# A change to a kernel

A Trainium2 kernel in raw Bass. Each change is traced through the code before it is run; then its result is given, and at the end why.

## The inputs

From the reference program:

~~~python
kernel_name = 'mk_conv_preact_d2_conv_nchw256_746050'
_drawn_inputs = setup_inputs
def setup_inputs(seed: int = 0):
    np.random.seed(seed)
    _w = jnp.asarray
    def _rec_inputs():
        import jax
        import jax.numpy as jnp
        _gk = jax.random.key(seed)
        x = -0.000125 + 0.9999 * jax.random.normal(jax.random.fold_in(_gk, 1), (8, 256, 128, 128), jnp.float32)
        return x
    x = _rec_inputs()
    def _L0_conv_setup():
        import jax, jax.numpy as jnp
        import numpy as np
        FC, FH, FW, CS = (8, 2, 2, 8)
        key = jax.random.key(seed)
        ks = jax.random.split(key, 6)
        n, c, h, w = (8, 256, 128, 128)
        hd = 256
        return {'x': jax.random.normal(ks[0], (n, c, h, w), dtype=jnp.float32), 'Wp': jax.random.normal(ks[1], (2 * hd, c), dtype=jnp.float32) * 0.05, 'bp': jax.random.normal(ks[2], (2 * hd,), dtype=jnp.float32) * 0.05, 'Wm': jax.random.normal(ks[3], (c, hd), dtype=jnp.float32) * 0.05, 'bm': jax.random.normal(ks[4], (c,), dtype=jnp.float32) * 0.05, 'alpha': jnp.ones((1,), jnp.float32), 'beta': jnp.zeros((1,), jnp.float32)}
    _L0_conv_all = _L0_conv_setup()
    _L0_conv_in = {k: v for k, v in _L0_conv_all.items() if k in ('Wp', 'bp', 'Wm', 'bm', 'alpha', 'beta', )}
    del _L0_conv_all
    def _L1_conv_setup():
        import jax, jax.numpy as jnp
        import numpy as np
        import math
        DCT_H = 64
        DCT_W = 64
        CHANNEL = 256
        REDUCTION = 16
        def _dct_basis(L, POS):
            f = np.arange(L)[:, None].astype(np.float64)
            p = np.arange(POS)[None, :].astype(np.float64)
            b = np.cos(np.pi * f * (p + 0.5) / POS) / math.sqrt(POS)
            b[1:] *= math.sqrt(2.0)
            return b
        def _dct_filters(h, w):
            L = h
            bh = _dct_basis(L, h)
            bw = _dct_basis(L, w)
            filt = np.einsum('lh,lw->lhw', bh, bw)
            return jnp.asarray(filt, dtype=jnp.float32)
        key = jax.random.key(seed)
        k1, k2, k3 = jax.random.split(key, 3)
        N, C, H, W = (32, CHANNEL, DCT_H, DCT_W)
        Cr = C // REDUCTION
        x = jax.random.normal(k1, (N, C, H, W), dtype=jnp.float32)
        w1 = jax.random.normal(k2, (Cr, C), dtype=jnp.float32) * (1.0 / math.sqrt(C))
        w2 = jax.random.normal(k3, (C, Cr), dtype=jnp.float32) * (1.0 / math.sqrt(Cr))
        return {'x': x, 'w1': w1, 'w2': w2}
    _L1_conv_all = _L1_conv_setup()
    _L1_conv_in = {k: v for k, v in _L1_conv_all.items() if k in ('w1', 'w2', )}
    del _L1_conv_all
    return {
        "x": x,
        "L0_conv_Wp": _L0_conv_in["Wp"],
        "L0_conv_bp": _L0_conv_in["bp"],
        "L0_conv_Wm": _L0_conv_in["Wm"],
        "L0_conv_bm": _L0_conv_in["bm"],
        "L0_conv_alpha": _L0_conv_in["alpha"],
        "L0_conv_beta": _L0_conv_in["beta"],
        "L1_conv_w1": _L1_conv_in["w1"],
        "L1_conv_w2": _L1_conv_in["w2"],
    }
def setup_inputs(seed=0):
    import zlib
    import numpy as np
    out = dict(_drawn_inputs(seed))
    spreads = {}
    factors = {'L1_conv_w1': 4.734, 'L1_conv_w2': 4.346}
    for name, (base, spread) in spreads.items():
        noise = np.random.default_rng([zlib.crc32(name.encode()), seed]).standard_normal(out[name].shape)
        drawn = base * np.exp(spread * noise) if base else spread * noise
        out[name] = jnp.asarray(drawn.astype(out[name].dtype))
    for name, factor in factors.items():
        out[name] = (out[name] * factor).astype(out[name].dtype)
    return out
~~~

## The kernel

This version passes the check below. Parts that the changes do not touch are left out, as marked.

~~~python
from contextlib import ExitStack
import concourse.bass as bass
from concourse import mybir
F32 = mybir.dt.float32
F32R = mybir.dt.float32r
BF16 = mybir.dt.bfloat16
ALU = mybir.AluOpType
ACT = mybir.ActivationFunctionType
AX = mybir.AxisListType
P = 128
HEADS = 8
CH = 32
CENTRES = 64
CS = 8
EPS = 1e-5
NORM2_MIN = 1e-24
LN_SCALE = 2.0 ** 20
LN2 = 0.6931471805599453
GATHER = 21
MIX = 22
ADD = 23
AHEAD = 4
SLOTS = 32
# ... lines 24 to 26 left out
SIGS = 24
def upto(index, each=1):
    return max(0, each * (index + 1))
def cluster_block(nc, x, wp_t, bp_col, bv_diag, wm_t, bm_col, alpha, beta, w1_t, w2_t, first_centre, out):
    N, C, H, W = x.shape
    K = C // P
    RH, RW = H // 2, W // 2
    ROWS = 4
    PX = ROWS * RW
    TILES = PX // P
    GROUPS = RH // ROWS
    PER = 4 * GROUPS
    NG = N * PER
    KT = HEADS // 2
# ... lines 41 to 47 stand in the diff
    BLOCKS = H // CS
    STEPS = NG + ADD + 8
    xf = x.rearrange("n (k p) h w -> n p k h w", p=P)
    xb = x.rearrange("n (k p) h w -> n p k (h w)", p=P)
    of = out.rearrange("n (k p) h w -> n p k h w", p=P)
    tmp = nc.dram_tensor("mixed", (NG, P, K * PX), F32, kind="Internal").ap()
    def place(G):
        n, r, g = G // PER, G // GROUPS % 4, G % GROUPS
# ... lines 56 to 61 stand in the diff
            for c in range(UNITS):
                if i == (2 + c * 44 // UNITS if n == 1 else PER * (n - 1) - 15 + c * 60 // UNITS):
                    found.append((n, c))
        return found
    def fold_at(i):
        return [(n, i - (PER * n - 16)) for n in range(1, N) if 0 <= i - (PER * n - 16) < 16]
    def gate_at(i):
        return [(n, i - (PER * n + PER + ADD - 1)) for n in range(N) if 0 <= i - (PER * n + PER + ADD - 1) < 7]
    SCALE0 = PER + ADD + 8
    def scale_at(i):
        return [(n, (i - PER * n - SCALE0) // 2) for n in range(N - 1)
                if 0 <= i - PER * n - SCALE0 < 2 * BANDS and (i - PER * n - SCALE0) % 2 == 0]
    ctx = ExitStack()
    with ctx:
        def sb(name, shape, dt=F32):
            return ctx.enter_context(nc.sbuf_tensor(name, shape, dt))
        def sem(name):
            return ctx.enter_context(nc.semaphore(name))
        def sems(name, count):
            return [sem(f"{name}{i}") for i in range(count)]
        xr = sb("xr", [P, SLOTS, K, PX])
        xh = sb("xh", [P, 2, K, PX], F32R)
        xl = sb("xl", [P, 2, K, PX], F32R)
        yh = sb("yh", [P, M, PX], F32R)
        yl = sb("yl", [P, M, PX], F32R)
        ysq = sb("ysq", [P, M, PX])
        hot = sb("hot", [P, 2, TILES, HS], BF16)
        hot_t = sb("hot_t", [P, HOTS, KT, PX], BF16)
        mv = sb("mv", [P, SIGS, TILES, HEADS])
# ... lines 91 to 97 stand in the diff
        zero = sb("zero", [P, KT * AGG], BF16)
        gath = sb("gath", [P, TILES * HEADS * CH])
        dsq = sb("dsq", [P, M, PX])
        dh = sb("dh", [P, M, PX], F32R)
# ... lines 102 to 104 left out
        wph = sb("wph", [P, K, 2 * C], F32R)
        wpl = sb("wpl", [P, K, 2 * C], F32R)
        wmh = sb("wmh", [P, M, C], F32R)
        wml = sb("wml", [P, M, C], F32R)
# ... lines 109 to 115 stand in the diff
        pool4 = sb("pool4", [P, K, BANDS, BLOCKS])
        usum = sb("usum", [P, K, BANDS])
        pl = sb("pl", [P, K, 4 * CENTRES])
# ... lines 119 to 124 stand in the diff
        bvd0 = sb("bvd0", [P, KT, CH])
        bvd = sb("bvd", [P, 2, KT, CH])
        bpf = sb("bpf", [P, 2, M])
        st1 = sb("st1", [P, M, 2 * GROUPS, 6])
        st4 = sb("st4", [P, 4, M, 2])
        st2 = sb("st2", [P, 2, M, 2])
        diag = sb("diag", [P, K, W])
        fin = sb("fin", [P, 2, 2, K, PX])
        ones = sb("ones", [P, 1])
        ident = sb("ident", [P, P])
        identb = sb("identb", [P, P], BF16)
        gsum = sb("gsum", [P, P])
        hsum = sb("hsum", [P, HPM, CH])
# ... lines 138 to 142 left out
        alpha_s, beta_s, s0_s, keep_s = cols[:, 4:5], cols[:, 5:6], cols[:, 6:7], cols[:, 7:8]
        nbeta, lnbias = cols[:, 10:11], cols[:, 11:12]
# ... lines 145 to 155 left out
        scale = [small[:, 60 + 4 * b:62 + 4 * b] for b in range(2)]
        offset = [small[:, 62 + 4 * b:64 + 4 * b] for b in range(2)]
        bank = [ctx.enter_context(nc.psum_tensor(f"bank{i}", [P, 512], F32)) for i in range(8)]
        y_ps = bank[0][:, :].rearrange("p (m f) -> p m f", m=M)
# ... lines 160 to 165 stand in the diff
        o_ps = bank[7][:, :].rearrange("p (m f) -> p m f", m=M)
        f_ps = bank[4]
        s_const = sem("const_loaded")
        s_zero = sem("cleared")
# ... lines 170 to 172 left out
        s_x = sems("x_loaded", 8)
        s_chunk = sems("chunk_loaded", CHUNKS)
        s_pooled = sem("chunk_pooled")
        s_squared = sem("chunk_squared")
        s_xh = sem("x_high")
        s_xl = sem("x_low")
        s_yp = sem("projected")
        s_yh = sem("y_high")
        s_yl = sem("y_low")
        s_sq = sem("y_squared")
        s_sim = sems("similar", TILES)
        s_rk = sem("ranked")
        s_hot = sems("one_hot", TILES)
        s_v = sem("values")
        s_vs = sem("values_scaled")
        s_n2 = sem("norms")
        s_nc = sem("norms_guarded")
        s_rn = sem("norms_inverted")
        s_z = sem("argument")
        s_ez = sem("exponential")
        s_mv = sem("similarity")
# ... lines 194 to 197 left out
        s_v3 = sem("values_part3")
        s_agg = sem("aggregated")
        s_tread = sem("aggregate_read")
        s_tab = sem("table_ready")
        s_g = sem("gathered")
        s_d = sem("weighted")
        s_dt = sem("weighted_transposed")
        s_dh = sem("weighted_high")
        s_dl = sem("weighted_low")
        s_o = sem("mixed_up")
        s_res = sem("added")
        s_bn = sem("row_statistics")
        s_tmp = sems("mixed_stored", 4)
        s_sums = sem("channel_sums")
        s_squares = sem("channel_squares")
        s_pl = sem("pooled_blocks")
        s_rstdn = sem("rstd_refined")
# ... lines 215 to 220 stand in the diff
        s_fr = sem("chain_read")
        s_var = sem("variance")
        s_rstd = sem("rstd_estimated")
        s_ws = sem("weights_scaled")
        s_wph = sem("weights_high")
        s_wpl = sem("weights_low")
# ... lines 227 to 229 left out
        s_gsum = sem("image_sums")
# ... lines 231 to 234 left out
        s_ab = sem("scale_ready")
        s_fin = sems("band_loaded", 2)
        s_scaled = sem("band_scaled")
# ... lines 238 to 254 left out
        def _(sp):
            for dst, src in ((bp_s, bp_col), (bm_s, bm_col), (alpha_s, alpha), (beta_s, beta), (s0_s, first_centre),
# ... lines 257 to 259 left out
                sp.dma_start(dst, src).then_inc(s_const, 16)
            def load_chunk(u):
                n, c = u // UNITS, u % UNITS
                k, b = c % K, c // K
                sp.wait_ge(s_squared, upto(u - CHUNKS))
                sp.dma_start(chunk[:, u % CHUNKS], xb[n, :, k, b * ROWS * W:(b + 1) * ROWS * W]
                             ).then_inc(s_chunk[u % CHUNKS], 16)
            def load_x(G):
                n, fh, fw, g = place(G)
                row, col = fh * RH + g * ROWS, fw * RW
                sp.wait_ge(s_x[G % 8], upto(G // 8 - 1, 16 * K))
# ... lines 271 to 276 stand in the diff
            def store_mixed(J):
                sp.wait_ge(s_res, upto(J))
                sp.wait_ge(s_tmp[J % 4], upto(J // 4 - 1, 16))
                sp.dma_start(tmp[J], xr[:, J % SLOTS].rearrange("p k f -> p (k f)")).then_inc(s_tmp[J % 4], 16)
            def transpose_hot(G):
                sp.wait_ge(s_g, upto(G - HOTS))
                sp.wait_ge(s_te[G % 4], upto(G // 4 - 1, 16 * TILES))
                for t in range(TILES):
                    sp.wait_ge(s_hot[t], upto(G))
                    sp.dma_start_transpose(hot_t[:, G % HOTS, :, t * P:(t + 1) * P], hot[:, G % 2, t]
                                           ).then_inc(s_te[G % 4], 16)
            def band_groups(n, b):
                fh, g = b // GROUPS, b % GROUPS
                first = n * PER + fh * 2 * GROUPS + g
                return first, first + GROUPS
            def load_band(q, n, b, before):
                sp.wait_ge(s_out[q % 2], upto(before // 2, 16 * 2 * K))
                for f, G in enumerate(band_groups(n, b)):
                    sp.wait_ge(s_tmp[G % 4], upto(G // 4, 16))
                    sp.dma_start(fin[:, q % 2, f].rearrange("p k f -> p (k f)"), tmp[G]).then_inc(s_fin[q % 2], 16)
            def store_band(q, n, b, halves):
                for f in range(2):
                    for k in range(K):
                        sp.dma_start(of[n, :, k, b * ROWS:(b + 1) * ROWS, f * RW:(f + 1) * RW],
                                     halves[f][:, k].rearrange("p (r c) -> p r c", c=RW)).then_inc(s_out[q % 2], 16)
# ... lines 302 to 339 left out
        def _(pool):
# ... lines 341 to 400 left out
            def normalised(n, part):
# ... lines 402 to 412 left out
                if part == 2:
                    pool.drain()
                    pool.tensor_tensor(flat, flat, csq[:, :], ALU.mult).then_inc(s_cen, 1)
# ... lines 416 to 425 left out
            def table_part(R, part):
# ... lines 427 to 429 left out
                if part < 2:
                    pool.drain()
                    for j, h in enumerate(halves):
                        pool.tensor_tensor(aggf[h], aggf[h], tab[h, R % 2, part, :, j, :], ALU.subtract)
                return op
# ... lines 435 to 441 stand in the diff
                pool.drain()
                pool.tensor_tensor(aggf[:, :, :], aggf[:, :, :], bvd[:, n % 2], ALU.add)
                pool.wait_ge(s_g, upto((R - 1) * GROUPS - 1))
                table_part(R, 0)
# ... lines 446 to 450 left out
            def image_sums(n):
                pool.wait_ge(s_gsum, upto(n))
# ... lines 453 to 481 left out
            def gate_scale(n):
# ... lines 483 to 492 left out
                pool.drain().then_inc(s_ab, 1)
# ... lines 494 to 503 left out
            for part in range(3):
                normalised(0, part)
            centres_low(0)
            for i in range(STEPS):
                G0, G2, G3, J1 = i, i - 2, i - 3, i - GATHER
# ... lines 509 to 514 stand in the diff
                    if link == 2:
                        read("fold", n, 0)
                        variance(gst1, var1, tm1, s_var)
                    if link == 4:
# ... lines 519 to 546 left out
                if on(G0):
                    pool.wait_ge(s_xh, upto(G0))
                    pool.tensor_tensor(xl[:, G0 % 2], xr[:, G0 % SLOTS], xh[:, G0 % 2].bitcast(F32),
                                       ALU.subtract).then_inc(s_xl, 1)
# ... lines 551 to 564 stand in the diff
                if on(J1):
                    pool.wait_ge(s_dh, upto(J1))
                    pool.wait_ge(s_o, upto(J1 - 1))
                    pool.tensor_tensor(dl[:, :, :], dsq[:, :, :], dh[:, :, :].bitcast(F32),
                                       ALU.subtract).then_inc(s_dl, 1)
        @block.scalar
        def _(act):
# ... lines 572 to 575 left out
            nc.scalar.activation(wmh[:, :, :], ws[:, :, 0:C], ACT.Copy).then_inc(s_wm, 1)
            def square_chunk(n, c):
                k, b, u = c % K, c // K, n * UNITS + c
                act.wait_ge(s_pooled, upto(u))
                nc.scalar.activation(chunk[:, u % CHUNKS], chunk[:, u % CHUNKS], ACT.Square,
                                     accum_out=usum[:, k, b:b + 1]).then_inc(s_squared, 1)
            def estimate(seen, count, log_var, var, rstd, told):
# ... lines 583 to 585 left out
                nc.scalar.activation(rstd, log_var, ACT.Exp, scale=-0.5).then_inc(told, 1)
            def weights_high(n, half):
                d = slice(half * C, half * C + C)
                act.wait_ge(s_ws, upto(n))
                nc.scalar.activation(wph[:, :, d], ws[:, :, d], ACT.Copy).then_inc(s_wph, 1)
            def projected(kind, n, link):
                act.wait_ge(s_f, upto(order[kind, n, link] - 1))
            def channel_sums(n, k):
                act.wait_ge(s_squared, upto(n * UNITS + UNITS - 1))
                act.drain()
                nc.scalar.activation(crs[:, :], pool4[:, k].rearrange("p a b -> p (a b)"), ACT.Copy,
                                     scale=1.0 / (H * W), accum_out=sums1[:, k, 0:1])
                nc.scalar.activation(usum[:, k], usum[:, k], ACT.Copy, scale=1.0 / (H * W),
                                     accum_out=sums1[:, k, 1:2]).then_inc(s_sums, 1)
            def fold_weights(n):
# ... lines 601 to 604 left out
                for k in range(K):
                    nc.scalar.activation(mcol[:, k].rearrange("p (a b) -> p a b", b=CH), hsum[:, :, :], ACT.Identity,
                                         scale=0.0, bias=gst1[:, k, 0:1])
# ... lines 608 to 615 left out
            def centre_values(n):
                projected("fold", n, 3)
                nc.scalar.activation(cvd[:, n % 2].rearrange("p r k c -> p (r k c)"), f_ps[:, :], ACT.Copy,
                                     scale=keep_mean).then_inc(s_fr, 1)
            def centre_norms(n):
# ... lines 621 to 623 left out
                nc.scalar.activation(crs[:, :], crs[:, :], ACT.Exp, scale=-0.5, bias=lnbias).then_inc(s_cni, 1)
            def centres_high(R):
                b, r = R % 2, R % 4
                act.wait_ge(s_cen, upto(R // 4))
                act.wait_ge(s_sim[TILES - 1], upto((R - 1) * GROUPS - 1))
                for h in range(HPM):
                    p, c = slice(CH * h, CH * h + CH), slice(h * CENTRES, (h + 1) * CENTRES)
                    op = nc.scalar.activation(ch[p, b, :, c], cen[p, :, r], ACT.Copy)
# ... lines 632 to 646 stand in the diff
                act.drain()
                nc.scalar.activation(tmp2, gate_sum, ACT.Identity, bias=ones[:, 0:1]).then_inc(s_gexp, 1)
            for c in range(UNITS):
                square_chunk(0, c)
# ... lines 651 to 655 left out
            for half in range(2):
                weights_high(0, half)
            centres(0)
            centre_values(0)
# ... lines 660 to 677 stand in the diff
                    if link == 3:
                        estimate(s_var, n, log1, var1, rstd1, s_rstd)
                    if link == 5:
                        fold_weights(n)
# ... lines 682 to 685 left out
                    if link == 10:
                        centre_norms(n)
                    if link == 14:
                        centres_high(4 * n)
# ... lines 690 to 739 stand in the diff
            n, b2 = N - 1, (N - 1) % 2
            act.wait_ge(s_ab, upto(n))
            for j in range(BANDS):
                q = n * BANDS + j
                if j < BANDS // 2:
                    band = xr[:, j:j + GROUPS + 1:GROUPS, 0]
                else:
                    act.wait_ge(s_fin[q % 2], upto(n * BANDS // 2 + (j - BANDS // 2) // 2, 32))
                    band = fin[:, q % 2, :, 0]
                nc.scalar.activation(band, band, ACT.Identity, scale=scale[b2][:, 0:1],
                                     bias=offset[b2][:, 0:1]).then_inc(s_last[0], 1)
        @block.vector
        def _(dve):
            V = nc.vector
# ... lines 754 to 767 left out
            V.tensor_scalar(more_alpha, alpha_s, 1.5, None, ALU.mult)
            dve.drain()
            V.tensor_scalar(keep_mean, keep_s, 1.0 / (CS * CS), None, ALU.mult)
            dve.drain().then_inc(s_zero, 1)
            def pool_chunk(n, c):
                k, b, u = c % K, c // K, n * UNITS + c
                dve.wait_ge(s_chunk[u % CHUNKS], upto(u // CHUNKS, 16))
                V.tensor_reduce(pool4[:, k, b], chunk[:, u % CHUNKS].rearrange("p (r b c) -> p b r c", b=BLOCKS, c=CS),
                                axis=AX.XY, op=ALU.add).then_inc(s_pooled, 1)
            def folded_bias(n):
                V.tensor_tensor(bpf[:, n % 2], bp_s, f_ps[:, 0:2], ALU.subtract)
                vb = f_ps[:, C:2 * C].rearrange("p (k j c) -> p k j c", k=KT, j=2)
# ... lines 780 to 783 left out
            def centre_squares(n):
                V.tensor_scalar(cn2, f_ps[:, :], NORM2_MIN, None, ALU.max).then_inc(s_fr, 1)
# ... lines 786 to 793 left out
            V.tensor_copy(gst1.rearrange("p k e -> p (k e)"), f_ps[:, 0:4]).then_inc(s_fr, 1)
            projected("fold", 0, 1)
            folded_bias(0)
# ... lines 797 to 816 stand in the diff
                    V.tensor_tensor(gath[:, :].rearrange("p (a c) -> p a c", c=CH),
                                    g_ps[:, :].rearrange("p (a c) -> p a c", c=CH),
# ... lines 819 to 828 stand in the diff
                    for t in range(TILES):
                        V.tensor_tensor(hot[:, G2 % 2, t].rearrange("p (h s) -> p h s", h=HEADS), sims[t],
                                        rank[:, t].rearrange("p (h o) -> p h o", o=1).broadcast_to(
                                            [P, HEADS, CENTRES]), ALU.is_equal).then_inc(s_hot[t], 1)
                for n, link in fold_at(i):
                    if link == 2:
                        projected("fold", n, 0)
                        V.tensor_copy(gst1.rearrange("p k e -> p (k e)"), f_ps[:, 0:4]).then_inc(s_fr, 1)
# ... lines 837 to 842 left out
                for n, link in gate_at(i):
                    if link == 2:
                        projected("gate", n, 0)
                        V.tensor_copy(gst2.rearrange("p k e -> p (k e)"), f_ps[:, 0:4]).then_inc(s_fr, 1)
                    if link == 4:
                        projected("gate", n, 1)
# ... lines 849 to 863 stand in the diff
                        op = V.scalar_tensor_tensor(yl[:, m], y_ps[:, m], bpf[:, G1 // PER % 2, m:m + 1],
                                                    yh[:, m].bitcast(F32), ALU.add, ALU.subtract)
                    op.then_inc(s_yl, 1)
                if on(G2):
                    dve.wait_ge(s_mv, upto(G2))
                    dve.wait_ge(s_v, upto(G2))
                    V.tensor_tensor(vals[:, G2 % 2, :, :, 0:CH].rearrange("p t h c -> p (t h) c"),
# ... lines 871 to 892 stand in the diff
                        dve.wait_ge(s_gexp, upto(n))
                        V.reciprocal(tmp2, tmp2).then_inc(s_grec, 1)
            n, b2 = N - 1, (N - 1) % 2
            dve.wait_ge(s_ab, upto(n))
            for j in range(BANDS):
# ... lines 898 to 900 left out
                else:
                    dve.wait_ge(s_fin[q % 2], upto(n * BANDS // 2 + (j - BANDS // 2) // 2, 32))
                    band = fin[:, q % 2, :, 1]
                V.tensor_scalar(band, band, scale[b2][:, 1:2], offset[b2][:, 1:2], ALU.mult,
                                ALU.add).then_inc(s_last[1], 1)
        @block.tensor
        def _(pe):
            mm = nc.tensor.matmul
            pe.wait_ge(s_ident, 1)
            pe.wait_ge(s_zero, 1)
            def three(out, terms):
                passes = [(a, b) for (ah, al), (bh, bl) in terms for a, b in ((ah, bh), (ah, bl), (al, bh))]
                for i, (a, b) in enumerate(passes):
                    op = mm(out, a, b, start=i == 0, stop=i == len(passes) - 1)
                return op
# ... lines 916 to 968 left out
            for i in range(STEPS):
                G1, G2, G3, J1, J2 = i - 1, i - 2, i - 3, i - GATHER, i - MIX
# ... lines 971 to 973 left out
                        fold(n, fold_links.index(link))
                for n, link in gate_at(i):
                    if link in gate_links:
# ... lines 977 to 990 stand in the diff
                    for t in range(TILES):
                        px = slice(t * P, (t + 1) * P)
                        pe.wait_ge(s_hot[t], upto(G2 - 1))
                        for m in range(M):
# ... lines 995 to 1000 stand in the diff
                    if J1 % GROUPS == 0:
                        pe.wait_ge(s_tab, upto(J1 // GROUPS))
                    for t in range(TILES):
                        for kt in range(KT):
                            c = t * 256 + kt * 64
                            for part in range(3):
                                op = mm(g_ps[:, c:c + 64], hot_t[:, J1 % HOTS, kt, t * P:(t + 1) * P],
# ... lines 1008 to 1024 stand in the diff
                    if G2 % PER == 0:
                        pe.wait_ge(s_wpl, upto(2 * (G2 // PER) + 1))
                    for t in range(TILES):
                        px = slice(t * P, (t + 1) * P)
                        op = three(v_ps[:, t].rearrange("p h c -> p (h c)"),
# ... lines 1030 to 1042 stand in the diff
                    if J2 == 0:
                        pe.wait_ge(s_wml, 1)
                    for m in range(M):
                        d = slice(m * P, (m + 1) * P)
# ... lines 1047 to 1053 stand in the diff
                           skip_group_check=True)
# ... lines 1055 to 1068 stand in the diff
    from concourse import mybir as _mybir
    from concourse.bass_utils import run_bass_kernel_spmd as _run
    a = {k: _np.asarray(v) for k, v in inputs.items()}
    C = a["x"].shape[1]
# ... lines 1073 to 1099 left out
~~~

## The check

Each version is built for the chip and then run in the instruction-level simulator with its race detector on. The run must end, and the outputs must be finite and agree with the reference within bounds. A version can fail by a data race, a semaphore race, a deadlock, NaN or inf, wrong values, a read of memory that it has not written, or a refusal by the build. The simulator fills memory that was never written with NaN and refuses most reads of bytes that still belong to an earlier tile.

## Change 1, to the kernel above

~~~diff
--- before.py
+++ after.py
@@ -41,7 +41,8 @@
     HS = HEADS * CENTRES
     M = HEADS * CH // P
     HPM = HEADS // M
-    AGG = 2 * (CH + 1)
+    PARTS = 3
+    AGG = PARTS * (CH + 1)
     HIDDEN = w1_t.shape[1]
     BANDS = H // ROWS
     UNITS = K * BANDS
@@ -56,6 +57,8 @@
         return n, r // 2, r % 2, g
     def on(G):
         return 0 <= G < NG
+    def diagonals(J):
+        return sum(place(G)[1] == place(G)[2] for G in range(J + 1))
     def units_at(i):
         found = []
         for n in range(1, N):
@@ -91,7 +94,7 @@
         vals = sb("vals", [P, 2, TILES, HEADS, CH + 1])
         vpart = sb("vpart", [P, 3, TILES, HEADS, CH + 1], BF16)
         rank = sb("rank", [P, TILES, HEADS])
-        rnorm = sb("rnorm", [P, 2, TILES * HEADS])
+        rnorm = sb("rnorm", [P, TILES * HEADS])
         lnn = sb("lnn", [P, TILES * HEADS])
         zarg = sb("zarg", [P, 2, TILES * HEADS])
         ez = sb("ez", [P, 2, TILES * HEADS])
@@ -109,7 +112,6 @@
         ch = sb("ch", [P, 2, M, HPM * CENTRES], F32R)
         cl = sb("cl", [P, 2, M, HPM * CENTRES], F32R)
         tab = sb("tab", [P, 2, 3, KT, 2, CH], BF16)
-        held = sb("held", [P, KT, CH])
         aggf = sb("aggf", [P, KT, CH])
         den = sb("den", [P, KT, 1])
         chunk = sb("chunk", [P, CHUNKS, ROWS * W])
@@ -119,6 +121,8 @@
         cen = sb("cen", [P, M, 4, CENTRES])
         csq = sb("csq", [P, M * 4 * CENTRES])
         crs = sb("crs", [P, M * 4 * CENTRES])
+        held = crs[:, 0:KT * AGG].rearrange("p (k q c) -> p k q c", k=KT, q=PARTS)
+        total = csq[:, K * P:K * P + KT * (CH + 1)].rearrange("p (k c) -> p k c", k=KT)
         mcol = csq[:, 0:K * P].rearrange("p (k d) -> p k d", k=K)
         cn2 = pl[:, :, :].rearrange("p k s -> p (k s)")
         cvd = sb("cvd", [P, 2, 4, KT, CH])
@@ -160,6 +164,7 @@
         n_ps = bank[0]
         s_ps = [bank[1], bank[2]]
         v_ps = bank[3][:, :].rearrange("p (t h c) -> p t h c", t=TILES, h=HEADS)
+        r_ps = [bank[5][:, 512 - 16 * (b + 1):512 - 16 * b] for b in range(2)]
         a_ps = bank[5][:, 0:KT * AGG].rearrange("p (k c) -> p k c", k=KT)
         g_ps = bank[6]
         d_ps = bank[6][:, :].rearrange("p (m f) -> p m f", m=M)
@@ -215,6 +220,8 @@
         s_cen = sem("centres_normalised")
         s_ch = sem("region_centres_high")
         s_rec = sem("totals_inverted")
+        s_den = sem("totals_counted")
+        s_dg = sem("diagonal_kept")
         s_grstdn = sem("image_rstd_refined")
         s_grec = sem("gate_inverted")
         s_f = sem("chain_projected")
@@ -271,6 +278,7 @@
                 if G >= SLOTS:
                     sp.wait_ge(s_tmp[(G - SLOTS) % 4], upto((G - SLOTS) // 4, 16))
                     sp.wait_ge(s_bn, upto(G - SLOTS))
+                    sp.wait_ge(s_dg, diagonals(G - SLOTS))
                 for k in range(K):
                     sp.dma_start(xr[:, G % SLOTS, k].rearrange("p (a b) -> p a b", b=RW),
                                  xf[n, :, k, row:row + ROWS, col:col + RW]).then_inc(s_x[G % 8], 16)
@@ -435,7 +443,12 @@
             def table_mean(R):
                 n, r = R // 4, R % 4
                 pool.wait_ge(s_tread, upto(R))
-                pool.tensor_tensor(aggf[:, :, :], held[:, :, :], cvd[:, n % 2, r], ALU.add)
+                pool.tensor_tensor(total, held[:, :, 0], held[:, :, 1], ALU.add)
+                pool.drain()
+                pool.tensor_tensor(total, total, held[:, :, 2], ALU.add)
+                pool.drain()
+                pool.tensor_scalar(den[:, :, :], total[:, :, CH:CH + 1], 1.0, None, ALU.add).then_inc(s_den, 1)
+                pool.tensor_tensor(aggf[:, :, :], total[:, :, 0:CH], cvd[:, n % 2, r], ALU.add)
                 pool.drain()
                 pool.wait_ge(s_rec, upto(R))
                 pool.tensor_tensor(aggf[:, :, :], aggf[:, :, :], den[:, :, :].broadcast_to([P, KT, CH]), ALU.mult)
@@ -509,6 +522,14 @@
                 if on(G3):
                     pool.wait_ge(s_v2, upto(G3))
                     pool.tensor_tensor(vpart[:, 2], vals[:, G3 % 2], vpart[:, 1], ALU.subtract).then_inc(s_v3, 1)
+                for n, b in scale_at(i):
+                    u = n * BANDS + b
+                    pool.wait_ge(s_ab, upto(n))
+                    pool.wait_ge(s_fin[u % 2], upto(u // 2, 32))
+                    for k in range(K):
+                        op = pool.tensor_scalar(fin[:, u % 2, :, k], fin[:, u % 2, :, k], scale[n % 2][:, k:k + 1],
+                                                offset[n % 2][:, k:k + 1], ALU.mult, ALU.add)
+                    op.then_inc(s_scaled, 1)
                 for n, link in fold_at(i):
                     if link == 0:
                         pooled_blocks(n)
@@ -551,14 +572,6 @@
                 for half in range(2):
                     if (i - half) % PER == 0 and PER <= i - half < NG:
                         weights_low((i - half) // PER, half)
-                for n, b in scale_at(i):
-                    u = n * BANDS + b
-                    pool.wait_ge(s_ab, upto(n))
-                    pool.wait_ge(s_fin[u % 2], upto(u // 2, 32))
-                    for k in range(K):
-                        op = pool.tensor_scalar(fin[:, u % 2, :, k], fin[:, u % 2, :, k], scale[n % 2][:, k:k + 1],
-                                                offset[n % 2][:, k:k + 1], ALU.mult, ALU.add)
-                    op.then_inc(s_scaled, 1)
                 if on(G2):
                     pool.wait_ge(s_v1, upto(G2))
                     pool.tensor_tensor(vals[:, G2 % 2], vals[:, G2 % 2], vpart[:, 0], ALU.subtract).then_inc(s_r1, 1)
@@ -632,15 +645,8 @@
                 op.then_inc(s_ch, 1)
             def hold_totals(R):
                 act.wait_ge(s_agg, upto(R * GROUPS + GROUPS - 1))
-                for j in range(2):
-                    h = slice(64 * j, 64 * j + 64)
-                    nc.scalar.activation(held[h], a_ps[h, :, j * (CH + 1):j * (CH + 1) + CH], ACT.Copy,
-                                              scale=keep_s[h])
-                for j in range(2):
-                    h, c = slice(64 * j, 64 * j + 64), j * (CH + 1) + CH
-                    op = nc.scalar.activation(den[h], a_ps[h, :, c:c + 1], ACT.Identity, scale=keep_s[h],
-                                              bias=ones[h])
-                op.then_inc(s_tread, 1)
+                nc.scalar.activation(held.rearrange("p k q c -> p (k q c)"),
+                                     a_ps.rearrange("p k c -> p (k c)"), ACT.Copy, scale=keep_s).then_inc(s_tread, 1)
             def gate(n):
                 projected("gate", n, 2)
                 nc.scalar.activation(gate_sum, f_ps[:, 0:2], ACT.Exp, scale=-1.0).then_inc(s_fr, 1)
@@ -660,18 +666,51 @@
             centre_norms(0)
             centres_high(0)
             for i in range(STEPS):
-                G0, G1, G2, G3, J1 = i, i - 1, i - 2, i - 3, i - GATHER
-                if on(G2):
-                    act.wait_ge(s_nc, upto(G2))
-                    nc.scalar.activation(lnn[:, :], rnorm[:, G2 % 2], ACT.Ln, scale=LN_SCALE)
-                    act.drain()
-                    nc.scalar.activation(rnorm[:, G2 % 2], lnn[:, :], ACT.Exp, scale=-0.5,
-                                         bias=lnbias).then_inc(s_rn, 1)
-                for n, c in units_at(i - 1):
-                    square_chunk(n, c)
+                G0, G1, G2, G3, J1, J3 = i, i - 1, i - 2, i - 3, i - GATHER, i - ADD
                 if on(G3):
                     act.wait_ge(s_r1, upto(G3))
                     nc.scalar.activation(vpart[:, 1], vals[:, G3 % 2], ACT.Copy).then_inc(s_v2, 1)
+                if on(G1):
+                    b = bpf[:, G1 // PER % 2]
+                    act.wait_ge(s_yp, upto(G1))
+                    act.wait_ge(s_sim[TILES - 1], upto(G1 - 1))
+                    for m in range(M):
+                        op = nc.scalar.activation(yh[:, m], y_ps[:, m], ACT.Identity, bias=b[:, m:m + 1])
+                    op.then_inc(s_yh, 1)
+                if i % PER == 0 and PER <= i < NG:
+                    weights_high(i // PER, 0)
+                if on(G2):
+                    act.wait_ge(s_z, upto(G2))
+                    nc.scalar.activation(zarg[:, G2 % 2], zarg[:, G2 % 2], ACT.Exp, scale=-1.0, bias=nbeta)
+                    act.drain()
+                    nc.scalar.activation(ez[:, G2 % 2], zarg[:, G2 % 2], ACT.Identity, bias=ones[:, 0:1]
+                                         ).then_inc(s_ez, 1)
+                R = (i - 19) // GROUPS
+                if (i - 19) % GROUPS == 0 and 0 <= R < 4 * N:
+                    hold_totals(R)
+                if on(G1):
+                    act.wait_ge(s_n2, upto(G1 - 1))
+                    for m in range(M):
+                        op = nc.scalar.activation(ysq[:, m], y_ps[:, m], ACT.Square, bias=b[:, m:m + 1])
+                    op.then_inc(s_sq, 1)
+                if i % PER == 1 and PER < i < NG:
+                    act.wait_ge(s_v, upto(i - 2))
+                    weights_high(i // PER, 1)
+                if on(G0):
+                    act.wait_ge(s_x[G0 % 8], upto(G0 // 8, 16 * K))
+                    act.wait_ge(s_v, upto(G0 - 2))
+                    act.wait_ge(s_xl, upto(G0 - 2))
+                    nc.scalar.activation(xh[:, G0 % 2], xr[:, G0 % SLOTS], ACT.Copy).then_inc(s_xh, 1)
+                if on(G2):
+                    act.wait_ge(s_mv, upto(G2))
+                    act.wait_ge(s_v3, upto(G2 - 2))
+                    nc.scalar.activation(vals[:, G2 % 2, :, :, CH:CH + 1].rearrange("p t h o -> p (t h) o"),
+                                         mv[:, G2 % SIGS].rearrange("p t (h o) -> p (t h) o", o=1), ACT.Copy)
+                if on(J1):
+                    act.wait_ge(s_dt, upto(J1))
+                    act.wait_ge(s_o, upto(J1 - 1))
+                    act.wait_ge(s_dl, upto(J1 - 1))
+                    nc.scalar.activation(dh[:, :, :], d_ps, ACT.Copy)
                 for n, link in fold_at(i):
                     if link in (0, 1):
                         channel_sums(n, link)
@@ -690,50 +729,34 @@
                 for n, link in gate_at(i):
                     if link == 5:
                         gate(n)
-                R = (i - 19) // GROUPS
-                if (i - 19) % GROUPS == 0 and 0 <= R < 4 * N:
-                    hold_totals(R)
                 R = (i + CENTRE_LEAD) // GROUPS
                 if (i + CENTRE_LEAD) % GROUPS == 0 and R < 4 * N and R % 4:
                     centres_high(R)
-                if on(G1):
-                    b = bpf[:, G1 // PER % 2]
-                    act.wait_ge(s_yp, upto(G1))
-                    act.wait_ge(s_sim[TILES - 1], upto(G1 - 1))
-                    for m in range(M):
-                        op = nc.scalar.activation(yh[:, m], y_ps[:, m], ACT.Identity, bias=b[:, m:m + 1])
-                    op.then_inc(s_yh, 1)
-                if i % PER == 0 and PER <= i < NG:
-                    weights_high(i // PER, 0)
-                if on(G2):
-                    act.wait_ge(s_z, upto(G2))
-                    nc.scalar.activation(zarg[:, G2 % 2], zarg[:, G2 % 2], ACT.Exp, scale=-1.0, bias=nbeta)
-                    act.drain()
-                    nc.scalar.activation(ez[:, G2 % 2], zarg[:, G2 % 2], ACT.Identity, bias=ones[:, 0:1]
-                                         ).then_inc(s_ez, 1)
-                if on(G1):
-                    act.wait_ge(s_n2, upto(G1 - 1))
-                    for m in range(M):
-                        op = nc.scalar.activation(ysq[:, m], y_ps[:, m], ACT.Square, bias=b[:, m:m + 1])
-                    op.then_inc(s_sq, 1)
-                if i % PER == 1 and PER < i < NG:
-                    act.wait_ge(s_v, upto(i - 2))
-                    weights_high(i // PER, 1)
-                if on(G0):
-                    act.wait_ge(s_x[G0 % 8], upto(G0 // 8, 16 * K))
-                    act.wait_ge(s_v, upto(G0 - 2))
-                    act.wait_ge(s_xl, upto(G0 - 2))
-                    nc.scalar.activation(xh[:, G0 % 2], xr[:, G0 % SLOTS], ACT.Copy).then_inc(s_xh, 1)
-                if on(J1):
-                    act.wait_ge(s_dt, upto(J1))
-                    act.wait_ge(s_o, upto(J1 - 1))
-                    act.wait_ge(s_dl, upto(J1 - 1))
-                    nc.scalar.activation(dh[:, :, :], d_ps, ACT.Copy)
-                    nc.scalar.activation(dsq[:, :, :], d_ps, ACT.Copy).then_inc(s_dh, 1)
                 if on(G2):
                     act.wait_ge(s_vs, upto(G2))
                     act.wait_ge(s_agg, upto(G2 - 1))
+                    act.drain()
                     nc.scalar.activation(vpart[:, 0], vals[:, G2 % 2], ACT.Copy).then_inc(s_v1, 1)
+                if on(J1):
+                    nc.scalar.activation(dsq[:, :, :], d_ps, ACT.Copy).then_inc(s_dh, 1)
+                for n, c in units_at(i - 1):
+                    square_chunk(n, c)
+                if on(G1):
+                    act.wait_ge(s_nc, upto(G1))
+                    nc.scalar.activation(lnn[:, :], rnorm[:, :], ACT.Ln, scale=LN_SCALE)
+                if on(J3):
+                    n, fh, fw, g = place(J3)
+                    if fh == fw:
+                        act.wait_ge(s_res, upto(J3))
+                        act.wait_ge(s_gsum, upto(n - 1))
+                        nc.scalar.activation(
+                            diag[:, :, fh * RH + g * ROWS:fh * RH + (g + 1) * ROWS],
+                            xr[:, J3 % SLOTS, :, g * ROWS:g * ROWS + (RW + 1) * (ROWS - 1) + 1:RW + 1],
+                            ACT.Copy).then_inc(s_dg, 1)
+                if on(G1):
+                    act.drain()
+                    act.wait_ge(s_agg, upto(G1 - 2))
+                    nc.scalar.activation(r_ps[G1 % 2], lnn[:, :], ACT.Exp, scale=-0.5, bias=lnbias).then_inc(s_rn, 1)
                 for n, link in gate_at(i):
                     if link == 2:
                         estimate(s_gvar, n, log2, var2, rstd2, s_grstd)
@@ -797,20 +820,20 @@
             projected("fold", 0, 4)
             centre_squares(0)
             for i in range(STEPS):
-                G1, G2, J1, J3 = i - 1, i - 2, i - GATHER, i - ADD
-                if on(G2):
-                    dve.wait_ge(s_n2, upto(G2))
-                    V.tensor_scalar(rnorm[:, G2 % 2], n_ps[:, 0:TILES * HEADS], NORM2_MIN, None,
-                                    ALU.max).then_inc(s_nc, 1)
-                if on(J3):
-                    dve.wait_ge(s_o, upto(J3))
-                    V.tensor_tensor(xr[:, J3 % SLOTS], xr[:, J3 % SLOTS], o_ps, ALU.add).then_inc(s_res, 1)
+                G1, G2, J1, J2, J3 = i - 1, i - 2, i - GATHER, i - MIX, i - ADD
                 if on(G2):
                     sims = [s_ps[t][:, :].rearrange("p (h s) -> p h s", h=HEADS) for t in range(TILES)]
                     for t in range(TILES):
                         dve.wait_ge(s_sim[t], upto(G2))
                         op = V.tensor_reduce(rank[:, t], sims[t], axis=AX.X, op=ALU.max)
                     op.then_inc(s_rk, 1)
+                if on(G2):
+                    dve.wait_ge(s_rk, upto(G2))
+                    dve.wait_ge(s_rn, upto(G2))
+                    if (i - 20) % GROUPS == 0 and i >= 20:
+                        dve.wait_ge(s_tread, upto((i - 20) // GROUPS))
+                    V.tensor_tensor(zarg[:, G2 % 2], rank[:, :, :].rearrange("p t h -> p (t h)"), r_ps[G2 % 2],
+                                    ALU.mult).then_inc(s_z, 1)
                 if on(J1):
                     dve.wait_ge(s_g, upto(J1))
                     dve.wait_ge(s_dt, upto(J1 - 1))
@@ -819,10 +842,6 @@
                                     mv[:, J1 % SIGS].rearrange("p t (h o) -> p (t h) o", o=1).broadcast_to(
                                         [P, TILES * HEADS, CH]), ALU.mult).then_inc(s_d, 1)
                 if on(G2):
-                    dve.wait_ge(s_rk, upto(G2))
-                    dve.wait_ge(s_rn, upto(G2))
-                    V.tensor_tensor(zarg[:, G2 % 2], rank[:, :, :].rearrange("p t h -> p (t h)"), rnorm[:, G2 % 2],
-                                    ALU.mult).then_inc(s_z, 1)
                     dve.wait_ge(s_agg, upto(G2 - 2))
                     if G2 >= 2:
                         dve.wait_ge(s_te[(G2 - 2) % 4], upto((G2 - 2) // 4, 16 * TILES))
@@ -849,15 +868,12 @@
                         V.tensor_scalar(hidden, f_ps[0:HIDDEN, 0:1], 0.0, None, ALU.max).then_inc(s_fr, 1)
                 R = (i - 19) // GROUPS
                 if (i - 19) % GROUPS == 0 and 0 <= R < 4 * N:
-                    dve.wait_ge(s_tread, upto(R))
+                    dve.wait_ge(s_den, upto(R))
                     V.reciprocal(den[:, :, :], den[:, :, :]).then_inc(s_rec, 1)
                 if on(G2):
                     dve.wait_ge(s_ez, upto(G2))
                     sig = mv[:, G2 % SIGS]
                     V.reciprocal(sig.rearrange("p t h -> p (t h)"), ez[:, G2 % 2]).then_inc(s_mv, 1)
-                    dve.wait_ge(s_v3, upto(G2 - 2))
-                    V.reciprocal(vals[:, G2 % 2, :, :, CH:CH + 1].rearrange("p t h o -> p (t h) o"),
-                                 ez[:, G2 % 2].rearrange("p (f o) -> p f o", o=1))
                 if on(G1):
                     dve.wait_ge(s_sq, upto(G1))
                     for m in range(M):
@@ -871,22 +887,25 @@
                                     v_ps.rearrange("p t h c -> p (t h) c"),
                                     sig.rearrange("p t (h o) -> p (t h) o", o=1).broadcast_to(
                                         [P, TILES * HEADS, CH]), ALU.mult).then_inc(s_vs, 1)
+                for n, c in units_at(i):
+                    pool_chunk(n, c)
                 if on(J3):
-                    n, fh, fw, g = place(J3)
                     dve.wait_ge(s_res, upto(J3))
-                    if fh == fw:
-                        corner = xr[:, J3 % SLOTS, :, g * ROWS:g * ROWS + (RW + 1) * (ROWS - 1) + 1:RW + 1]
-                        V.tensor_copy(diag[:, :, fh * RH + g * ROWS:fh * RH + (g + 1) * ROWS], corner)
                     for m in range(M):
                         op = V.bn_stats(st1[:, m, J3 % (2 * GROUPS), :], xr[:, J3 % SLOTS, m])
                     op.then_inc(s_bn, 1)
-                for n, c in units_at(i):
-                    pool_chunk(n, c)
+                if on(G1):
+                    dve.wait_ge(s_n2, upto(G1))
+                    V.tensor_scalar(rnorm[:, :], n_ps[:, 0:TILES * HEADS], NORM2_MIN, None, ALU.max).then_inc(s_nc, 1)
+                if on(J2):
+                    dve.wait_ge(s_o, upto(J2))
+                    V.tensor_tensor(xr[:, J2 % SLOTS], xr[:, J2 % SLOTS], o_ps, ALU.add).then_inc(s_res, 1)
                 if on(J3) and J3 % GROUPS == GROUPS - 1:
                     dve.wait_ge(s_bn, upto(J3))
                     region_statistics(J3 // PER, J3 // GROUPS % 4)
                 for n, link in gate_at(i):
                     if link == 0:
+                        dve.wait_ge(s_dg, upto(diagonals(n * PER + PER - 1) - 1))
                         V.tensor_reduce(trace, diag[:, :, :], axis=AX.X, op=ALU.add)
                         dve.drain().then_inc(s_gsum, 1)
                     if link == 5:
@@ -977,14 +996,8 @@
                         clear("gate", n, gate_links.index(link))
                         gate(n, gate_links.index(link))
                 if on(G2):
-                    pe.wait_ge(s_sq, upto(G2))
                     pe.wait_ge(s_yl, upto(G2))
-                    for t in range(TILES):
-                        for m in range(M):
-                            c = HEADS * t + HPM * m
-                            op = mm(n_ps[:, c:c + HPM], ysq[:, m, t * P:(t + 1) * P], hsum[:, :, 0], start=True,
-                                    stop=True)
-                    op.then_inc(s_n2, 1)
+                    pe.wait_ge(s_yh, upto(G2))
                     R = G2 // GROUPS
                     if G2 % GROUPS == 0:
                         pe.wait_ge(s_c, upto(R))
@@ -995,6 +1008,17 @@
                             op = three(s_ps[t][:, m * 256:(m + 1) * 256],
                                        [((yh[:, m, px], yl[:, m, px]), (ch[:, R % 2, m], cl[:, R % 2, m]))])
                         op.then_inc(s_sim[t], 1)
+                if on(G1):
+                    b = G1 % 2
+                    pe.wait_ge(s_xl, upto(G1))
+                    pe.wait_ge(s_nc, upto(G1 - 1))
+                    if G1 % PER == 0:
+                        pe.wait_ge(s_wpl, upto(2 * (G1 // PER)))
+                    for m in range(M):
+                        d = slice(m * P, (m + 1) * P)
+                        op = three(y_ps[:, m], [((wph[:, k, d], wpl[:, k, d]), (xh[:, b, k], xl[:, b, k]))
+                                                for k in range(K)])
+                    op.then_inc(s_yp, 1)
                 if on(J1):
                     pe.wait_ge(s_te[J1 % 4], upto(J1 // 4, 16 * TILES))
                     pe.wait_ge(s_dh, upto(J1 - 1))
@@ -1008,17 +1032,6 @@
                                         tab[:, J1 // GROUPS % 2, part, kt].rearrange("p j c -> p (j c)"),
                                         start=part == 0, stop=part == 2)
                     op.then_inc(s_g, 1)
-                if on(G1):
-                    b = G1 % 2
-                    pe.wait_ge(s_xl, upto(G1))
-                    pe.wait_ge(s_nc, upto(G1 - 1))
-                    if G1 % PER == 0:
-                        pe.wait_ge(s_wpl, upto(2 * (G1 // PER)))
-                    for m in range(M):
-                        d = slice(m * P, (m + 1) * P)
-                        op = three(y_ps[:, m], [((wph[:, k, d], wpl[:, k, d]), (xh[:, b, k], xl[:, b, k]))
-                                                for k in range(K)])
-                    op.then_inc(s_yp, 1)
                 if on(G2):
                     b = G2 % 2
                     pe.wait_ge(s_vs, upto(G2 - 1))
@@ -1030,13 +1043,6 @@
                                    [((xh[:, b, k, px], xl[:, b, k, px]),
                                      (wph[:, k, C:2 * C], wpl[:, k, C:2 * C])) for k in range(K)])
                     op.then_inc(s_v, 1)
-                if on(J1):
-                    pe.wait_ge(s_d, upto(J1))
-                    for m in range(M):
-                        for t in range(TILES):
-                            c = t * 256 + m * P
-                            op = nc.tensor.transpose(d_ps[:, m, t * P:(t + 1) * P], gath[:, c:c + P], ident[:, :])
-                    op.then_inc(s_dt, 1)
                 if on(J2):
                     pe.wait_ge(s_dl, upto(J2))
                     pe.wait_ge(s_res, upto(J2 - 1))
@@ -1047,7 +1053,15 @@
                         op = three(o_ps[:, m], [((wmh[:, k, d], wml[:, k, d]), (dh[:, k], dl[:, k]))
                                                 for k in range(M)])
                     op.then_inc(s_o, 1)
+                if on(J1):
+                    pe.wait_ge(s_d, upto(J1))
+                    for m in range(M):
+                        for t in range(TILES):
+                            c = t * 256 + m * P
+                            op = nc.tensor.transpose(d_ps[:, m, t * P:(t + 1) * P], gath[:, c:c + P], ident[:, :])
+                    op.then_inc(s_dt, 1)
                 if on(G3):
+                    pe.wait_ge(s_z, upto(min(G3 + 1, NG - 1)))
                     if G3 % GROUPS == 0:
                         pe.wait_ge(s_tread, upto(G3 // GROUPS - 1))
                         mm(a_ps, zero[:, 0:P], zero[:, :].rearrange("p (k c) -> p k c", k=KT), start=True, stop=False,
@@ -1055,14 +1069,24 @@
                     pe.wait_ge(s_v3, upto(G3))
                     for t in range(TILES):
                         for kt in range(KT):
-                            for part in range(3):
-                                op = mm(a_ps[:, kt, :], hot[:, G3 % 2, t, kt * P:(kt + 1) * P],
-                                        vpart[:, part, t, 2 * kt:2 * kt + 2, :].rearrange("p h c -> p (h c)"),
+                            for j in range(2):
+                                h = 2 * kt + j
+                                op = mm(a_ps[64 * j:64 * j + 64, kt].rearrange("p (q c) -> p q c", q=PARTS),
+                                        hot[:, G3 % 2, t, h * CENTRES:(h + 1) * CENTRES], vpart[:, :, t, h, :],
                                         start=False, stop=False, skip_group_check=True)
                     if G3 % GROUPS == GROUPS - 1:
                         op = mm(a_ps, zero[:, 0:P], zero[:, :].rearrange("p (k c) -> p k c", k=KT), start=False,
                                 stop=True, skip_group_check=True)
                     op.then_inc(s_agg, 1)
+                if on(G1):
+                    pe.wait_ge(s_sq, upto(G1))
+                    pe.wait_ge(s_yl, upto(G1))
+                    for t in range(TILES):
+                        for m in range(M):
+                            c = HEADS * t + HPM * m
+                            op = mm(n_ps[:, c:c + HPM], ysq[:, m, t * P:(t + 1) * P], hsum[:, :, 0], start=True,
+                                    stop=True)
+                    op.then_inc(s_n2, 1)
 def kernel(**inputs):
     import numpy as _np
     import concourse.bacc as _bacc
~~~

### Trace

1. The hunks in order.
 - `AGG` becomes 3*33 = 99.
 - `diagonals` is new.
 - `rnorm` loses its double buffer. `held` moves into `crs`, and `total` is a new view of `csq`.
 - `r_ps` is two 16-column strips at the end of bank 5. `s_den` and `s_dg` are new.
 - `load_x` also waits on `s_dg`.
 - `table_mean` sums three parts on Pool, and Pool's band scaling moves earlier in the trip.
 - `hold_totals` is one copy.
 - The ACT loop is reordered. ACT takes over the `vals` count column and the `diag` copy, and writes its Exp into `r_ps`.
 - DVE reads `r_ps`, adds the residual at J2 rather than J3, and clamps norms for G1.
 - PE moves norms to G1 at the end of the trip, reorders its blocks, and aggregates in 64-column tiles.

2. Sizes. H = W = 128 gives GROUPS 16, PER 64, NG 512, KT 4, M 2, TILES 2. `a_ps` takes columns 0 to 395 of bank 5 and `r_ps` takes 496:512 and 480:496, so no bytes overlap. `crs` and `csq` hold 2*4*64 = 512 floats. `held` uses 396 of `crs`. `total` uses `csq` 256 to 387, beside `mcol` at 0 to 255. SBUF shrinks: 64 and 512 bytes go, and `zero` grows by 264.

3. Are the new matmuls legal? The output `a_ps[64j:64j+64, kt]` is [64, 3, 33], lhsT is [128, 64], and `vpart[:, :, t, h, :]` is [128, 3, 33]. The output's start partition, 0 or 64, picks the column tile, and K is 128, so there is no second row tile. The Trainium skill on TensorE allows such column tiles. The opening `start=True` pass clears and writes all 396 columns on all partitions, so later `start=False` passes accumulate. Head h = 2kt + j lands on half j, column block kt, which is the layout `held[p, k, q, c]` expects. Summing q on Pool restores the old total, and the 1.0 once given as bias is now added to column CH.

4. Bank 5 now has PE, ACT and DVE on it, and the PSUM page counts two engines on one bank and quadrant as a collision even at disjoint columns.
 - At trip i ACT writes r(i-1) after `s_agg, upto(G1 - 2)`, that is aggregation i-3, the one PE issues in trip i.
 - The next aggregation, i-2 in trip i+1, waits `s_z, upto(min(G3 + 1, NG - 1))`, i.e. z(i-1). DVE raises that after reading r(i-1), which follows `s_rn`.
 - ACT writing r(i-1) against DVE reading r(i-2): ACT's Exp block in the same trip waited `s_z, upto(G2)` = z(i-2).
 - The clearing pass comes after the same `s_z` wait.

5. The remaining bank 5 access is `hold_totals`. At i=19 it waits for aggregation 15 and follows the wait on z(17). DVE's next read, z(18) at i=20, waits `s_tread` for R=0. PE's aggregation 16 at i=19 also waits that. At i=35 and i=36 the numbers are R=1 and z(34). At the end, i=515, R=31 waits aggregation 511, which waited z(511), and no DVE read remains. Every pair has an edge.

6. `rnorm` is single now. DVE writes G1 at trip i; its next write is at i+1, after z at i+1 waited `s_rn` for i-1, which follows Ln and Exp. `lnn` has a drain between Ln and Exp.

7. Bank 0. Norms of G1 overwrite y of G1 after `s_sq` and `s_yl`, the last readers. The next projection waits `s_nc, upto(G1 - 1)`. `sim` keeps `s_yl` and gains `s_yh`; `yh` is rewritten after `s_sim`, and `yl` after `s_sq`, which follows that. `ysq` is rewritten after `s_n2`.

8. DVE lost `dve.wait_ge(s_v3, upto(G2 - 2))`. Does its write of `vals[..., 0:CH]` race Pool's read for part 2 of G2-2? DVE still waits `s_agg, upto(G2 - 2)` before `hot`, and that aggregation waited `s_v3` of the same group. So the order survives. The count column, now ACT's, waits `s_mv` and `s_v3` itself, and a drain precedes the copy to `vpart[:, 0]`. Pool's in-place subtraction follows `s_v1`.

9. `held` shares `crs` with `channel_sums` and `centre_norms`. Holds fall at i mod 64 = 19, 35, 51, 3; fold links run from 48 to 63. The hold at 51 comes after the sums at 48 and 49, and before link 10 at 58. The table for R=2 must be ready for J1=32 at i=53; there ACT waits `s_dt`, whose chain passes gather and `s_tab`, so Pool's read of `held` is over before 58. The hold at 67 follows `centres_high` at 62, which waited `s_cen`, raised at the end of `normalised`. The exact Pool lines using `crs` are left out.

10. `total` is written by Pool between the same points, with drains after each sum. `mcol` is disjoint. Other `csq` users belong to later fold links; some of those lines are left out. `s_den` follows the `den` write, DVE waits it before the reciprocal, and Pool multiplies after `s_rec`.

11. `diag`. For G=32, `load_x` waits one `s_dg`, counted at ACT trip 23, while G=32 is wanted near trip 28. DVE's trace at i = 64n+86 waits for the full count through J=64n+63, and ACT copies that in the same trip after `s_nc`, which DVE raised earlier. The next image's first copy waits `s_gsum`. The last index is 60 + 195 = 255, inside 256.

12. Could the new ACT order close a cycle?
 - ACT in trip i waits `s_dt(J1)`; PE needs `s_d`, given by DVE right after z.
 - Mixing J2 needs `s_dl` from Pool's previous trip.
 - Norms need `s_sq` and `s_yl`, behind ACT's Exp. ACT's late Ln needs `s_nc`, behind those norms; the next trip's z needs `s_rn`. No loop.
 - DVE's `s_den` wait needs `hold_totals`, placed before everything that waits on DVE's later work.
 - `pool_chunk` at trip i precedes `s_nc`, and ACT squares the previous trip's chunks before waiting it.

13. ACT's fold work now follows `s_dt` of the same trip. That would hang only if PE's fold in trip i needed ACT's fold of trip i. Printed ACT links are 0, 1, 3, 5, 10, 14, and the printed DVE consumer of the sums is at link 2; `fold_links` is left out. Pool's earlier band scaling waits `s_fin`; the sync order is left out too, but `s_ab` at 64n+92 precedes the first scaling at 64n+95.

14. The residual for J2 waits `s_o(J2)`, and PE's next mix waits `s_res`. bn and `diag` read J3 one trip later, after `s_res`. DVE's multiply has one PSUM operand, which the engine allows.

15. No printed line yields a fault. The riskiest new access is `r_ps` in bank 5, closed by `pe.wait_ge(s_z, upto(min(G3 + 1, NG - 1)))` together with `act.wait_ge(s_agg, upto(G1 - 2))`. Residual risk lies in the unseen fold links and the aliases of `crs` and `csq`. The forecast is a pass.

Verdict before the run: it passes the check (chance of passing: 79 in 100).

### Result

The version failed with a data race.

~~~text
RaceCondition: Single-core race (core 0)
READ(pool4) without proper synchronization with prior op WRITE(pool4) which is DVE instruction #743, but this READ is only synchronized with DVE instructions through #738.
Prior Instruction I-39816 : DVE TensorReduce wait:S[chunk_loaded1]>=528 out=[dt.float32@pool4_set+512:[[1024, 128], [1, 16]]] in=[dt.float32@chunk_set+512:[[2048, 128], [8, 16], [128, 4], [1, 8]]] op=AluOpType.add axis=AxisListType.XY  update:S[chunk_pooled]++1
Current Instruction I-20375 : ACT Activation out=[dt.float32@crs_set:[[512, 128], [1, 512]], dt.float32@small_set+2:[[96, 128], [1, 1]]] in=[dt.float32@pool4_set+512:[[1024, 128], [1, 512]], 0, 0.00006103515625, 0] func=ActivationFunctionType.Copy 
~~~

## Trying a fix

`in=pool4_set+512` is `channel_sums(1, 1)` on ACT at trip 49, reading all of `pool4[:, 1]`. The prior DVE write waits `chunk_loaded1` >= 528 = 33*16, so u = 129: image 2, c = 1, k = 1, b = 0. `units_at(49)` places it in trip 49 too, and `pool_chunk` waits only `s_chunk`; that load needs squares only through u = 125. Before the change, ACT's fold work preceded `s_sq`, and DVE waits `s_sq` ahead of `pool_chunk`, which ordered the overwrite. Change 1 moved the fold loop behind that increment. DVE must wait until the previous image's sums have been read. `s_sums` rises K = 2 times per image, so `upto(n * K - 1)` in `pool_chunk` supplies this for every image and both halves, and keeps the new ACT order.

~~~diff
--- before.py
+++ after.py
@@ -796,4 +796,5 @@
                 k, b, u = c % K, c // K, n * UNITS + c
                 dve.wait_ge(s_chunk[u % CHUNKS], upto(u // CHUNKS, 16))
+                dve.wait_ge(s_sums, upto(n * K - 1))
                 V.tensor_reduce(pool4[:, k, b], chunk[:, u % CHUNKS].rearrange("p (r b c) -> p b r c", b=BLOCKS, c=CS),
                                 axis=AX.XY, op=ALU.add).then_inc(s_pooled, 1)
~~~

Image 0 waits for 0, image 1 for 2, image 2 for 4, so every overwrite follows both reads. ACT's trip 49 reaches the second sum after needing only DVE work placed before `pool_chunk`, such as `s_d` and `s_mv`, so no cycle appears. The next increments of `s_sums` come after later squares, which need `s_pooled`. The remaining risk is a second fault in the reordered fold links or the `crs` and `csq` aliases, which rest partly on left-out lines. Chance of passing: 69 in 100.

The patched version passed the check.

The run confirms that the missing order was DVE's overwrite of `pool4` behind ACT's sums, and that this wait closes no cycle in the simulator; the patched version was not run on a chip. The patch cures the fault and keeps the change. It asks slightly more than the hazard needs: chunk 0 of the next image now also waits for the k=1 sum, whose input it does not overwrite. Putting ACT's fold loop back ahead of `s_sq` would also restore the order against `pool_chunk`, but that was not run.

## Why change 1 failed

The deciding rule is in the Trainium skill's architecture page: engines run in parallel, and unsynchronised access to the same memory is a real hazard. Before the change, ACT ran the fold links ahead of both its `s_ez` and its `s_sq` work of that trip, and DVE waited for both before `pool_chunk`. On a chip, ACT could sum a band of the wrong image.

The trace in hindsight. Step 9 wrote "after the sums at 48 and 49" but asked only about `crs`. Step 13 noted that "ACT's fold work now follows `s_dt` of the same trip" and tested that move for a hang alone. Step 12 treated `pool_chunk` in the same way. No step asked who rewrites `pool4`, the input of the moved read. Step 15's "No printed line yields a fault" was therefore false, and the risk it placed in `r_ps`, the unseen fold links and the aliases was not where the fault lay.

The printed lines were enough to raise the question, though some of DVE's fold lines are left out and it is the race message that shows no wait there supplies the order. `units_at` at n=2 gives 49 for c=0 and c=1, and `fold_at` gives link 1 of image 1 at 49. DVE's waits in that trip were checked against ACT's new order for a cycle, but not for whether they still held the `pool4` overwrite behind the read. The patched version added only the missing wait and passed, so the other reordering held in that run.

To carry over. When a block is moved later on one engine's queue, list each buffer it reads or writes and find the next conflicting access on another engine. Then check that some wait, direct or through a chain of semaphores, still orders that access after the moved block, above all in a trip where both fall.
